# A change to a kernel

A Trainium2 kernel in raw Bass. Each change is traced through the code before it is run; then its result is given, and at the end why.

## The inputs

From the reference program:

~~~python
kernel_name = 'mk_prb_d1_jaxref_r2_8f7a01'
_drawn_inputs = setup_inputs
def setup_inputs(seed: int=0):
    np.random.seed(seed)
    _w = jnp.asarray
    def _L0_attn_setup():
        import jax, jax.numpy as jnp
        import numpy as np
        import math
        N_HEADS = 16
        DIM = 512
        B, S = (2, 1024)
        def _split_heads(x, n_heads):
            b, s, d = x.shape
            dh = d // n_heads
            return x.reshape(b, s, n_heads, dh).transpose(0, 2, 1, 3)
        key = jax.random.key(seed)
        ks = jax.random.split(key, 9)
        std = 0.02
        inp = {'query': jax.random.normal(ks[0], (B, S, DIM), dtype=jnp.float32), 'mask': jnp.ones((B, S), dtype=jnp.int64), 'q_w': jax.random.normal(ks[1], (DIM, DIM), dtype=jnp.float32) * std, 'q_b': jnp.zeros((DIM,), dtype=jnp.float32), 'k_w': jax.random.normal(ks[2], (DIM, DIM), dtype=jnp.float32) * std, 'k_b': jnp.zeros((DIM,), dtype=jnp.float32), 'v_w': jax.random.normal(ks[3], (DIM, DIM), dtype=jnp.float32) * std, 'v_b': jnp.zeros((DIM,), dtype=jnp.float32), 'out_w': jax.random.normal(ks[4], (DIM, DIM), dtype=jnp.float32) * std, 'out_b': jnp.zeros((DIM,), dtype=jnp.float32)}
        return inp
    _L0_attn_in = _L0_attn_setup()
    def _L0_ffn_setup():
        import jax, jax.numpy as jnp
        import numpy as np
        D_MODEL = 512
        key = jax.random.key(seed)
        k_x, k_w, k_a1, k_a2 = jax.random.split(key, 4)
        x = jax.random.normal(k_x, (4, 1024, D_MODEL), dtype=jnp.float32)
        weight = jax.random.normal(k_w, (D_MODEL, D_MODEL), dtype=jnp.float32) * 0.02
        aux_weight1 = jax.random.normal(k_a1, (D_MODEL, D_MODEL), dtype=jnp.float32) * 0.02
        aux_weight2 = jax.random.normal(k_a2, (D_MODEL, D_MODEL), dtype=jnp.float32) * 0.02
        bias = jnp.zeros((D_MODEL,), dtype=jnp.float32)
        return {'x': x, 'weight': weight, 'aux_weight1': aux_weight1, 'aux_weight2': aux_weight2, 'bias': bias}
    _L0_ffn_in = _L0_ffn_setup()
    _d = {'L0_attn_query': _L0_attn_in['query'], 'L0_attn_mask': _L0_attn_in['mask'], 'L0_attn_q_w': _L0_attn_in['q_w'], 'L0_attn_q_b': _L0_attn_in['q_b'], 'L0_attn_k_w': _L0_attn_in['k_w'], 'L0_attn_k_b': _L0_attn_in['k_b'], 'L0_attn_v_w': _L0_attn_in['v_w'], 'L0_attn_v_b': _L0_attn_in['v_b'], 'L0_attn_out_w': _L0_attn_in['out_w'], 'L0_attn_out_b': _L0_attn_in['out_b'], 'L0_ffn_weight': _L0_ffn_in['weight'], 'L0_ffn_aux_weight1': _L0_ffn_in['aux_weight1'], 'L0_ffn_aux_weight2': _L0_ffn_in['aux_weight2'], 'L0_ffn_bias': _L0_ffn_in['bias']}
    _x0 = _d['L0_attn_query']
    _d['L0_attn_query'] = jax.random.normal(jax.random.fold_in(jax.random.key(seed), 1), (4, 2048, 512), dtype=_x0.dtype)
    del _x0
    return _d
def setup_inputs(seed=0):
    import zlib
    import numpy as np
    out = dict(_drawn_inputs(seed))
    spreads = {'L0_attn_q_b': (0.0, 0.8),
     'L0_attn_k_b': (0.0, 2.0),
     'L0_attn_v_b': (0.0, 0.315),
     'L0_attn_out_b': (0.0, 0.1),
     'L0_ffn_bias': (0.0, 0.1)}
    factors = {'L0_attn_q_w': 8.0, 'L0_attn_k_w': 8.0, 'L0_attn_v_w': 8.0}
    for name, (base, spread) in spreads.items():
        noise = np.random.default_rng([zlib.crc32(name.encode()), seed]).standard_normal(out[name].shape)
        drawn = base * np.exp(spread * noise) if base else spread * noise
        out[name] = jnp.asarray(drawn.astype(out[name].dtype))
    for name, factor in factors.items():
        out[name] = (out[name] * factor).astype(out[name].dtype)
    return out
~~~

## The kernel

This version passes the check below. Parts that the changes do not touch are left out, as marked.

~~~python
from contextlib import ExitStack
import concourse.bass as bass
from concourse import mybir
F32 = mybir.dt.float32
F32R = mybir.dt.float32r
ACT = mybir.ActivationFunctionType
ALU = mybir.AluOpType
AX = mybir.AxisListType
P = 128
BATCH, SEQ, DIM = 4, 2048, 512
HEADS = 16
DH = DIM // HEADS
CT = DIM // P
BLK = 512
JT = BLK // P
BLOCKS = BATCH * SEQ // BLK
# ... lines 17 to 19 left out
DMA = 16
PRIME = 16
KT = SEQ // P
QT = SEQ // P
QB = SEQ // BLK
ALL_HEADS = BATCH * HEADS
GROUP = 4
ROWS = 3 * DH
MROW = ROWS
SM_BANKS, ST_BANKS = 4, 3
UNITS = KT * QB
PER_TILE = UNITS // KT
AHEAD = 4
# ... lines 33 to 37 left out
LOAD_AT = [6, 7, 9, 10, 12, 13, 15]
CHAINS = [[0, 2, 5, 8, 10, 13]]
MERGE_AFTER = 0
POOL_TILES = [kt for kt in range(KT) if not any(kt in tiles for tiles in CHAINS)]
POOL_ADDS = len(POOL_TILES) - 1
JOINED = len(CHAINS[0]) * DMA
JOIN_AFTER = {1: 2, 3: 3, 5: 4, 7: 5}
SLOT = {kt: i % 7 for i, kt in enumerate([*range(1, 13), 14, 15])} | {13: 7}
# ... lines 46 to 51 stand in the diff
    slot = SM_TURN.index(what) - SM_BANKS
    while SM_TURN[slot] is None:
        slot -= SM_BANKS
    return SM_TURN[slot], int(slot < 0)
def st_slot(u):
    return u + (u >= 22) + (u >= 44)
def st_place(u):
# ... lines 59 to 64 stand in the diff
def tile_before(kt):
    same = [t for t in SLOT if SLOT[t] == SLOT[kt]]
    i = same.index(kt)
    return same[i - 1], int(i == 0)
def build_weights(nc, x, w, dram, keep, first):
    with ExitStack() as own:
        sb = lambda name, shape, dt=F32: own.enter_context(nc.sbuf_tensor(name, shape, dt))
        sem = lambda name: own.enter_context(nc.semaphore(name))
# ... lines 73 to 75 left out
        o_hi, o_lo = tiled(first["q_stack"]), tiled(first["k_stack"])
        bank = own.enter_context(nc.psum_tensor("w_bank", [P, 8, BLK], F32))
        loaded = {n: sem(f"loaded_{n}") for n in raw}
        ident_ready, bank_ready, high_ready, bank_free = sem("ident_ready"), sem("bank_ready"), sem("high_ready"), sem("bank_free")
        small_loaded, wo_stored = sem("small_loaded"), sem("wo_stored")
        loaded["x"] = sem("loaded_x")
# ... lines 82 to 131 left out
        def _(dve):
            x_in, stats, mean_var, rstd = keep["x_in"], keep["stats"], keep["mean_var"], keep["rstd"]
# ... lines 134 to 146 left out
                    last = nc.vector.tensor_scalar(keep["xn"][:, j], x_in[:, j], mean_var[:, j, 0:1], rstd[:, j:j + 1],
                                                   ALU.subtract, ALU.mult)
# ... lines 149 to 193 left out
def load_v(eng, dram, h, v_pair, loaded):
    v_rows = dram["v"][bass.ds((h // HEADS) * SEQ, SEQ), bass.ds((h % HEADS) * DH, 2 * DH)]
    eng.dma_start(v_pair[:], v_rows.rearrange("(t p) d -> p t d", p=P)).then_inc(loaded, DMA)
def load_head(eng, dram, h, q_stack, k_stack, loaded):
    for i in range(len(PARTS)):
        load_part(eng, dram, h, i, q_stack, k_stack, loaded)
def build_project(nc, x, dram, keep, first):
    with ExitStack() as own:
        sb = lambda name, shape, dt=F32: own.enter_context(nc.sbuf_tensor(name, shape, dt))
        sem = lambda name: own.enter_context(nc.semaphore(name))
        x_in = [keep["x_in"], sb("x_in1", [P, JT, DIM])]
        stats, mean_var, rstd, xn = keep["stats"], keep["mean_var"], keep["rstd"], keep["xn"]
        xt_hi = [keep["xt_hi"], sb("xt_hi1", [P, CT, BLK], F32R)]
        xt_lo = [keep["xt_lo"], sb("xt_lo1", [P, CT, BLK], F32R)]
        qk_hi, qk_lo = sb("qk_hi", [P, 2, CT, BLK], F32R), sb("qk_lo", [P, 2, CT, BLK], F32R)
        v_out, y_out = sb("v_out", [P, JT, DIM]), sb("y_out", [P, JT, DIM])
        turned = own.enter_context(nc.psum_tensor("turned", [P, CT, BLK], F32))
        RING = 4
        proj = own.enter_context(nc.psum_tensor("proj", [P, RING, BLK], F32))
        x_loaded = [sem("x_loaded0"), sem("x_loaded1")]
        stats_ready, mean_ready, var_ready, rstd_ready = sem("stats_ready"), sem("mean_ready"), sem("var_ready"), sem("rstd_ready")
        xn_ready, turned_ready, xt_hi_ready, xt_lo_ready = sem("xn_ready"), sem("turned_ready"), sem("xt_hi_ready"), sem("xt_lo_ready")
# ... lines 216 to 226 stand in the diff
                    body(i * 2 + par, par, True)
            for par in range(2):
                body(BLOCKS - 2 + par, par, par == 0 or not ahead)
        block = own.enter_context(nc.Block())
        @block.sync
        def _(sp):
            tokens = lambda t, n: t[bass.ds(n * BLK, BLK), :].rearrange("(j p) c -> p j c", p=P)
            channels = lambda t, n: t[bass.ds((n // TB) * DIM, DIM), bass.ds((n % TB) * BLK, BLK)].rearrange(
                "(g p) t -> p g t", p=P)
            sp.sem_inc(x_loaded[0], PRIME)
            sp.sem_inc(x_loaded[1], PRIME)
            for s in (*qk_stored, v_stored, y_stored):
                sp.sem_inc(s, PRIME)
            sp.sem_inc(x_loaded[0], DMA)
            sp.dma_start(x_in[1][:], tokens(x, 1)).then_inc(x_loaded[1], DMA)
            def body(n, par, ahead):
                for t, names in enumerate((("q_hi", "q_lo"), ("k_hi", "k_lo"))):
# ... lines 244 to 255 stand in the diff
                if ahead:
                    sp.dma_start(x_in[par][:], tokens(x, n + 2)).then_inc(x_loaded[par], DMA)
            with sp.Fori(0, BLOCKS // 2 - 1) as i:
                for par in range(2):
                    body(i * 2 + par, par, True)
            for s in qk_stored:
                sp.wait_ge(s, PRIME + 2 * DMA * TB)
# ... lines 263 to 274 stand in the diff
                pool.wait_ge(var_ready, n + 1)
                nc.gpsimd.tensor_tensor(rstd[:], rstd[:], keep["power"][:], ALU.pow).then_inc(rstd_ready, 1)
# ... lines 277 to 282 stand in the diff
                    pool.wait_ge(half_y, n * JT + j + 1)
                    nc.gpsimd.tensor_tensor(y_out[:, j], y_out[:, j], keep["row_bias"][:, 2], ALU.add).then_inc(y_ready, 1)
            pool.sem_inc(rstd_ready, 1)
            for i, stack in enumerate((first["k_stack"], first["k_stack1"])):
                nc.gpsimd.memset(stack[MROW:MROW + 1, :].bitcast(F32), 1.0).then_inc(ones_ready, 1)
                pool.wait_ge(ones_ready, i + 1)
            pairs(pool, body, True)
        @block.scalar
        def _(act):
            act.sem_inc(hi_ready, PRIME)
            def turn_high(n, par):
                for c in range(CT):
                    act.wait_ge(turned_ready, n * CT + c + 1)
                    nc.scalar.activation(xt_hi[par][:, c], turned[:, c], ACT.Copy).then_inc(xt_hi_ready, 1)
            def body(n, par, ahead):
                for t in range(2):
                    act.wait_ge(qk_stored[t], PRIME + n * (2 * DMA))
                    for g in range(CT):
                        u = t * CT + g
                        act.wait_ge(proj_ready, n * UNITS + u + 1)
                        nc.scalar.activation(qk_hi[:, t, g], proj[:, u % RING], ACT.Identity,
                                             bias=keep["qk_bias"][:, t, g:g + 1]).then_inc(hi_ready, 1)
# ... lines 305 to 311 stand in the diff
        @block.vector
        def _(dve):
            dve.sem_inc(proj_free, PRIME)
            dve.sem_inc(xn_ready, PRIME)
# ... lines 316 to 320 left out
            def aggregate(n):
# ... lines 322 to 325 left out
                nc.vector.tensor_scalar(rstd[:], mean_var[:, :, 1], EPS, None, ALU.add).then_inc(var_ready, 1)
            def normalize(n, par):
                dve.wait_ge(rstd_ready, n + 1)
                for j in range(JT):
                    last = nc.vector.tensor_scalar(xn[:, j], x_in[par][:, j], mean_var[:, j, 0:1], rstd[:, j:j + 1],
                                                   ALU.subtract, ALU.mult)
                last.then_inc(xn_ready, 1)
            def turn_low(n, par):
                for c in range(CT):
# ... lines 335 to 357 stand in the diff
                    dve.wait_ge(hi_ready, PRIME + n * (2 * CT) + u + 1)
                    nc.vector.scalar_tensor_tensor(qk_lo[:, t, g], proj[:, u % RING], keep["qk_bias"][:, t, g:g + 1],
                                                   qk_hi[:, t, g].bitcast(F32), ALU.add,
                                                   ALU.subtract).then_inc(proj_free, 1)
                    if u == CT and ahead:
                        aggregate(n + 1)
                    if u == CT + 1 and ahead:
# ... lines 365 to 388 stand in the diff
                dve.sem_inc(s, 1)
            pairs(dve, body, True)
        @block.tensor
        def _(pe):
            w_hi, w_lo = keep["w_hi"], keep["w_lo"]
            def turn(n, par):
                pe.wait_ge(xn_ready, PRIME + n + 1)
                for c in range(CT):
                    for j in range(JT):
# ... lines 398 to 413 stand in the diff
                pe.wait_ge(xt_lo_ready, n * CT + CT)
                x_hi = lambda c: xt_hi[par][:, c]
# ... lines 416 to 423 stand in the diff
                if ahead:
# ... lines 425 to 432 stand in the diff
                                 lambda c: w_lo[:, 2 + t, c]).then_inc(proj_ready, 1)
            pe.sem_inc(turned_ready, CT)
            pairs(pe, body, True)
def build_attend(nc, dram, out, first):
    with ExitStack() as own:
# ... lines 438 to 452 stand in the diff
        ctx_out = [sb(f"ctx_out{s}", [P, BLK]) for s in range(2)]
        st_bank = ps("st_bank", [P, ST_BANKS, BLK])
        sm_bank = ps("sm_bank", [P, SM_BANKS, BLK])
# ... lines 456 to 464 stand in the diff
        join_due, joined = sem("join_due"), [sem("joined0"), sem("joined1")]
        pool_added, sums_ready, recip_ready, context_ready = sem("pool_added"), sem("sums_ready"), sem("recip_ready"), sem("context_ready")
        pv_copied, sums_copied = sem("pv_copied"), sem("sums_copied")
        context_stored = [sem("context_stored0"), sem("context_stored1")]
        wo_hi, wo_lo = sb("wo_hi_sb", [P, CT, DIM], F32R), sb("wo_lo_sb", [P, CT, DIM], F32R)
# ... lines 470 to 476 left out
        w_loaded = sem("wo_loaded")
        ctx_loaded, y_loaded = [sem("ctx_loaded0"), sem("ctx_loaded1")], [sem("y_loaded0"), sem("y_loaded1")]
        hi_ready, lo_ready, bank_ready, res_ready = sem("ctx_hi_ready"), sem("ctx_lo_ready"), sem("out_bank_ready"), sem("res_ready")
        stored = [sem("stored0"), sem("stored1")]
        HEAD_DMAS = len(PARTS)
        CTX_DMAS = QB
        def heads(eng, body, extra=0):
# ... lines 484 to 500 left out
        block = own.enter_context(nc.Block())
        @block.sync
# ... lines 503 to 510 stand in the diff
            def store(h, r):
                sp.wait_ge(context_ready, PRIME + h + 1)
                for q in range(QB):
                    sp.dma_start(dram["ctx"][bass.ds(h * DH, DH), q * BLK:(q + 1) * BLK],
                                 ctx_out[r % 2][q * DH:(q + 1) * DH, :]).then_inc(context_stored[r % 2], DMA)
# ... lines 516 to 518 left out
            tokens = lambda t, n: t[bass.ds(n * BLK, BLK), :].rearrange("(j p) c -> p j c", p=P)
            def load_y(n, par):
                sp.dma_start(y_in[par], tokens(dram["y"], n)).then_inc(y_loaded[par], DMA)
            def store_result(n, par):
                if isinstance(n, int) and n == BLOCKS - 1:
                    for j in range(JT):
                        sp.wait_ge(res_ready, PRIME + n * JT + j + 1)
                        sp.dma_start(tokens(out, n)[:, j], res[par][:, j]).then_inc(stored[par], DMA)
# ... lines 527 to 535 stand in the diff
                    for n in range(2):
                        sp.wait_ge(lo_ready, n + 1)
                        load_context(n + 2, n)
                    sp.wait_ge(tile_used, PRIME + h * KT + KT)
                    load_y(1, 1)
                    store_result(0, 0)
                    load_y(2, 0)
                    store_result(1, 1)
                    load_y(3, 1)
                if more >= 2:
                    load_row(following + 1, (r + 2) % GROUP)
                if more == 1:
                    sp.wait_ge(sums_ready, PRIME + h + 1)
# ... lines 549 to 554 stand in the diff
                        load_context(n, n)
            heads(sp, body)
            for s in context_stored:
                sp.wait_ge(s, PRIME + CTX_DMAS * DMA * ALL_HEADS // 2)
            def output(n, par, ahead):
# ... lines 560 to 566 left out
            sp.wait_ge(stored[0], PRIME + DMA * BLOCKS // 2)
            sp.wait_ge(stored[1], PRIME + DMA * BLOCKS // 2 + (JT - 1) * DMA)
        @block.gpsimd
# ... lines 570 to 578 stand in the diff
                    pool.wait_ge(sums_ready, PRIME + h - 1)
                pool.wait_ge(probs_ready, PRIME + h * UNITS + QB * (kt + 1))
                one = tile_at(r, POOL_TILES[0]) if i == 0 else total
                if i:
                    pool.wait_ge(pool_added, PRIME + h * POOL_ADDS + i)
                nc.gpsimd.tensor_tensor(total[:], one[:], tile_at(r, kt)[:], ALU.add).then_inc(pool_added, 1)
            def join(h, r, j):
                pool.wait_ge(probs_ready, PRIME + h * UNITS + QB * (CHAINS[0][j] + 1))
                if j == 1:
                    pool.wait_ge(tile_used, PRIME + h * KT + CHAINS[0][0] + 1)
                if j > 1 or not (isinstance(h, int) and h < 2):
                    pool.wait_ge(joined[r % 2], landed(h, j - 1))
                pool.sem_inc(join_due, 1)
                nc.gpsimd.dma_start(dma_sum[r % 2][:], tile_at(r, CHAINS[0][j])[:],
                                    accum_op=ALU.add).then_inc(joined[r % 2], DMA)
# ... lines 594 to 611 left out
            def body(h, r, more, following):
                for i in range(POOL_ADDS):
                    if i == SCALE_ADD:
                        scale(h, r)
                    if more >= 1:
                        sum_up(following, (r + 1) % GROUP, i)
                    if i == MERGE_AFTER:
                        merge(h, r)
            heads(pool, body)
        @block.scalar
        def _(act):
# ... lines 623 to 646 left out
            def high(n, par):
                act.wait_ge(ctx_loaded[par], (n // 2) * DMA + DMA)
                act.wait_ge(res_ready, PRIME + n * JT - JT)
                nc.scalar.activation(ctx_hi[par], ctx_in[par], ACT.Copy).then_inc(hi_ready, 1)
            def load(h, r, i):
                if i < len(PARTS):
                    load_part(act, dram, h, i, q_st[r], k_st[r], head_loaded[r])
                elif r % 2:
# ... lines 655 to 660 stand in the diff
                for kt in range(CUT, KT):
                    exps(h, r, kt)
                    if kt in LOAD_AT and more >= GROUP - 1:
                        load(h + GROUP - 1, (r + GROUP - 1) % GROUP, LOAD_AT.index(kt))
                if more:
                    for kt in range(CUT):
                        exps(following, (r + 1) % GROUP, kt)
                        if kt == 1:
                            copy_pv(h, r)
                        if kt in LOAD_AT and more >= GROUP:
                            load(h + GROUP, r, LOAD_AT.index(kt))
                        if kt == CUT - 1:
                            copy_sums(h, r)
                else:
                    copy_pv(h, r)
                    high(2, 0)
                    copy_sums(h, r)
# ... lines 678 to 681 left out
        def _(dve):
# ... lines 683 to 685 left out
            def negate(s):
                dve.wait_ge(turned_ready, s + 1)
                nc.vector.tensor_scalar(max_row[:], turn_bank, -1.0, None,
                                        ALU.mult).then_inc(max_row_ready, 1)
# ... lines 690 to 696 left out
            def maxima(s, k, units, sums_of):
                if units:
                    if k == 0:
                        dve.wait_ge(row_max_ready, PRIME + s)
                    dve.wait_ge(max_scores_ready, s * UNITS + k + 1)
                    nc.vector.tensor_reduce(part_max[:, k:k + 1], sm_bank[:, sm_place(k)], AX.X,
                                            ALU.max).then_inc(max_scores_read, 1)
                if k in RECIPS and sums_of is not None:
                    recip(*sums_of, RECIPS.index(k))
            def begin(s, units=True, new=True, sums_of=None):
                for k in range(BEGIN):
                    if k == TURN_UNIT and new:
                        negate(s - 1)
                    maxima(s, k, units, sums_of)
            def rest(s, units=True, sums_of=None):
                for k in range(BEGIN, UNITS):
                    maxima(s, k, units, sums_of)
                if units:
# ... lines 715 to 721 stand in the diff
                dve.wait_ge(hi_ready, n + 1)
                nc.vector.tensor_tensor(ctx_lo[par], ctx_in[par], ctx_hi[par].bitcast(F32),
                                        ALU.subtract).then_inc(lo_ready, 1)
            def results(n, par):
                dve.wait_ge(y_loaded[par], (n // 2) * DMA + DMA)
                dve.wait_ge(stored[par], PRIME + (n // 2) * DMA)
                for j in range(JT):
                    dve.wait_ge(bank_ready, n * JT + j + 1)
                    nc.vector.tensor_tensor(res[par][:, j], out_banks[j], y_in[par][:, j],
                                            ALU.add).then_inc(res_ready, 1)
            def high(n, par):
                dve.wait_ge(tile_used, PRIME + ALL_HEADS * KT - KT)
                dve.wait_ge(ctx_loaded[par], DMA)
                nc.vector.tensor_copy(ctx_hi[par], ctx_in[par]).then_inc(hi_ready, 1)
            def body(h, r, more, following):
                if more == 0:
                    for n in range(2):
                        high(n, n)
                        low(n, n)
                    dve.wait_ge(tile_used, PRIME + h * KT + KT)
                    dve.wait_ge(pool_added, PRIME + h * POOL_ADDS + adds_after(RESULT_TILES[1]))
                    results(0, 0)
                    low(2, 0)
                    results(1, 1)
                    for piece in range(len(RECIPS)):
                        recip(h, r, piece)
                else:
                    rest(following + 1, units=more >= 2, sums_of=(h, r))
                    begin(following + 2, units=more >= 3, new=more >= 2, sums_of=(h, r))
# ... lines 751 to 757 left out
        def _(pe):
# ... lines 759 to 761 left out
            def max_scores(s, r, k):
                q, b = divmod(k, QB)
                if k == 0:
                    pe.wait_ge(head_loaded[r], PRIME + (s // GROUP) * (HEAD_DMAS * DMA) + HEAD_DMAS * DMA)
                old, back = sm_before(k)
                if old == "max":
                    pe.wait_ge(max_row_ready, s)
                elif old == "sum":
                    pe.wait_ge(sums_copied, PRIME + s - 1)
                else:
                    pe.wait_ge(max_scores_read, PRIME + s * UNITS - back * UNITS + old + 1)
                nc.tensor.matmul(sm_bank[:, sm_place(k)], q_st[r][0:ROWS, q * P:(q + 1) * P],
                                 k_st[r][0:ROWS, b * BLK:(b + 1) * BLK], start=True,
                                 stop=True).then_inc(max_scores_ready, 1)
            def turn_max(s, s_next=True):
                pe.wait_ge(row_max_ready, PRIME + s + 1)
                if s_next:
                    pe.wait_ge(max_scores_read, PRIME + s * UNITS + UNITS + sm_before("max")[0] + 1)
                nc.tensor.transpose(turn_bank, row_max[:], ident[:]).then_inc(turned_ready, 1)
# ... lines 781 to 793 left out
            def use(h, r, kt):
                if kt == 0:
                    pe.wait_ge(pv_copied, PRIME + h)
                    if r % 2 == 0:
                        pe.wait_ge(v_loaded[r // 2], PRIME + (h // GROUP) * DMA + DMA)
                pe.wait_ge(probs_ready, PRIME + h * UNITS + QB * (kt + 1))
                tile = tile_at(r, kt)
                spread(pv_bank, v_sb[r // 2][:, kt, (r % 2) * DH:(r % 2 + 1) * DH], tile, kt == 0, kt == KT - 1).then_inc(tile_used, 1)
            def add_up(h, r, more):
                if more >= 2:
                    pe.wait_ge(max_scores_read, PRIME + h * UNITS + 2 * UNITS + sm_before("sum")[0] + 1)
                pe.wait_ge(joined[r % 2], landed(h, len(CHAINS[0])))
                spread(sum_bank, ones[:], dma_sum[r % 2], True, True).then_inc(sums_ready, 1)
            def both_scores(h, r, kt, following, more):
                if kt < KT - AHEAD:
                    s, ahead, k0 = following, 1, PER_TILE * (kt + AHEAD)
                else:
                    s, ahead, k0 = following + 1, 2, PER_TILE * (kt - KT + AHEAD)
                if k0 == TURN_UNIT and more >= 1:
                    turn_max(following, more >= 2)
                for q in range(QB):
# ... lines 815 to 822 stand in the diff
                if p:
                    use(0, 0, 2 * p - 2)
                    use(0, 0, 2 * p - 1)
            def body(h, r, more, following, to_turn):
                r1 = (r + 1) % GROUP
                for p in range(CUT // 2, KT // 2):
                    both_scores(h, r, 2 * p, to_turn, more)
                    both_scores(h, r, 2 * p + 1, to_turn, more)
                    use(h, r, 2 * p - 2)
                    use(h, r, 2 * p - 1)
                if more >= 1:
                    for p in range(CUT // 2):
                        both_scores(following, r1, 2 * p, to_turn + 1, more - 1)
                        both_scores(following, r1, 2 * p + 1, to_turn + 1, more - 1)
                        if p == 0:
                            use(h, r, KT - 2)
                            use(h, r, KT - 1)
                        else:
                            use(following, r1, 2 * p - 2)
                            use(following, r1, 2 * p - 1)
                        if p == CUT // 2 - 1:
                            add_up(h, r, more)
                else:
                    use(h, r, KT - 2)
                    use(h, r, KT - 1)
            def output(n, par, ahead):
                pe.wait_ge(lo_ready, n + 1)
                for j in range(JT):
                    pe.wait_ge(res_ready, PRIME + n * JT + j - JT + 1)
# ... lines 852 to 858 stand in the diff
            output(0, 0, True)
            output(1, 1, True)
            add_up(ALL_HEADS - 1, (ALL_HEADS - 1) % GROUP, 0)
            block_pairs(pe, output)
def build_program(nc, x, w, out):
    x, out = x.flatten_outer_dims(), out.flatten_outer_dims()
    scratch = lambda name, shape: nc.dram_tensor(name, shape, F32, kind="Internal").ap()
    dram = {n: scratch(f"s_{n}", [BATCH * DIM, SEQ]) for n in ("q_hi", "q_lo", "k_hi", "k_lo", "ctx")}
    dram |= {n: scratch(f"s_{n}", [BATCH * SEQ, DIM]) for n in ("v", "y")}
    dram |= {n: scratch(f"s_{n}", [DIM, DIM]) for n in ("wo_hi", "wo_lo")}
    with ExitStack() as outer, ExitStack() as ctx:
        sb = lambda name, shape, dt=F32: outer.enter_context(nc.sbuf_tensor(name, shape, dt))
        first = {
            "q_stack": sb("q_stack0", [P, SEQ], F32R), "k_stack": sb("k_stack0", [P, SEQ], F32R),
            "loaded": outer.enter_context(nc.semaphore("head_loaded0")),
            "part_max": sb("part_max", [P, UNITS]), "row_max": sb("row_max", [P, QT]),
# ... lines 875 to 889 stand in the diff
        ctx.close()
        build_attend(nc, dram, out, first)
_NAMES = {
# ... lines 893 to 911 left out
~~~

## The check

Each version is built for the chip and then run in the instruction-level simulator with its race detector on. The run must end, and the outputs must be finite and agree with the reference within bounds. A version can fail by a data race, a semaphore race, a deadlock, NaN or inf, wrong values, a read of memory that it has not written, or a refusal by the build. The simulator fills memory that was never written with NaN and refuses most reads of bytes that still belong to an earlier tile.

## Change 1, to the kernel above

~~~diff
--- before.py
+++ after.py
@@ -46,6 +46,21 @@
 SCALE_ADD = 8
 RESULT_TILES = [9, 11]
 SM_TURN = [*range(TURN_UNIT), "max", *range(TURN_UNIT, SUM_UNIT), "sum", *range(SUM_UNIT, UNITS), None, None]
+MAX_FROM = 10
+TURN_AT = 13
+BLOCK_UNITS = 2 * CT + 2 * JT
+HEAD_MAXIMA = UNITS + AHEAD * PER_TILE
+def early_maxima(n, u):
+    if not isinstance(n, int) or n < BLOCKS - 2:
+        return range(0)
+    if n == BLOCKS - 2:
+        return range(4 * (u - MAX_FROM), 4 * (u - MAX_FROM) + 4) if u >= MAX_FROM else range(0)
+    first = 4 * (BLOCK_UNITS - MAX_FROM) + 4 * min(u, 2 * CT) + 3 * max(u - 2 * CT, 0)
+    return range(first, first + (4 if u < 2 * CT else 3))
+TURN_SLOT = early_maxima(BLOCKS - 1, TURN_AT)[0]
+V_STORED, Y_STORED = PRIME + DMA * BLOCKS, PRIME + DMA * (BLOCKS - 1) + JT * DMA
+def early_slot(k):
+    return k + (k >= TURN_SLOT)
 def sm_place(what):
     return SM_TURN.index(what) % SM_BANKS
 def sm_before(what):
@@ -59,6 +74,7 @@
     return st_slot(u) % ST_BANKS
 def st_units_before(u):
     return next(v for v in range(u - 1, u - UNITS, -1) if st_place(v % UNITS) == st_place(u)) + 1
+assert early_maxima(BLOCKS - 1, BLOCK_UNITS - 1)[-1] == HEAD_MAXIMA - 1 and UNITS < TURN_SLOT
 assert UNITS == 64 and len(SM_TURN) % SM_BANKS == 0 and st_slot(UNITS - 1) == 65
 def adds_after(kt):
     return max(1, POOL_TILES.index(kt))
@@ -216,11 +232,18 @@
         proj_ready, hi_ready, proj_free = sem("proj_ready"), sem("hi_ready"), sem("proj_free")
         tanh_ready, half_y, y_ready = sem("tanh_ready"), sem("half_y"), sem("y_ready")
         qk_stored = [sem("q_stored"), sem("k_stored")]
-        v_stored, y_stored = sem("v_stored"), sem("y_stored")
+        v_stored, y_stored = first["v_stored"], first["y_stored"]
         max_ready, max_read, row_ready = sem("max_ready0"), sem("max_read0"), sem("row_ready0")
-        HEAD_UNITS, BESIDE = KT * QB, (KT * QB + AHEAD * PER_TILE) // (2 * CT + 2 * JT)
+        row_turned, row_negated = sem("row_turned0"), sem("row_negated0")
+        HEAD_UNITS = KT * QB
         ones_ready = sem("ones_ready")
         UNITS = 2 * CT + 2 * JT
+        def y_first(n):
+            return isinstance(n, int) and n == BLOCKS - 1
+        def v_unit(n):
+            return 2 * CT + JT * y_first(n)
+        def y_unit(n):
+            return 2 * CT + JT * (not y_first(n))
         def pairs(eng, body, ahead):
             with eng.Fori(0, BLOCKS // 2 - 1) as i:
                 for par in range(2):
@@ -244,12 +267,18 @@
                     sp.wait_ge(proj_free, PRIME + n * UNITS + CT * (t + 1))
                     sp.dma_start(channels(dram[names[0]], n), qk_hi[:, t].bitcast(F32)).then_inc(qk_stored[t], DMA)
                     sp.dma_start(channels(dram[names[1]], n), qk_lo[:, t].bitcast(F32)).then_inc(qk_stored[t], DMA)
-                sp.wait_ge(proj_free, PRIME + n * UNITS + 2 * CT + JT)
-                sp.dma_start(tokens(dram["v"], n), v_out[:]).then_inc(v_stored, DMA)
-                if isinstance(n, int) and n == BLOCKS - 1:
+                if not y_first(n):
+                    sp.wait_ge(proj_free, PRIME + n * UNITS + v_unit(n) + JT)
+                    sp.dma_start(tokens(dram["v"], n), v_out[:]).then_inc(v_stored, DMA)
+                if y_first(n):
                     for j in range(JT):
                         sp.wait_ge(y_ready, n * JT + j + 1)
                         sp.dma_start(tokens(dram["y"], n)[:, j], y_out[:, j]).then_inc(y_stored, DMA)
+                    sp.wait_ge(row_negated, 1)
+                    sp.dma_start(first["q_stack"][MROW:MROW + 1, :].bitcast(F32),
+                                 first["max_row"][:].bitcast(F32)).then_inc(first["row_loaded"], DMA)
+                    sp.wait_ge(proj_free, PRIME + n * UNITS + v_unit(n) + JT)
+                    sp.dma_start(tokens(dram["v"], n), v_out[:]).then_inc(v_stored, DMA)
                 else:
                     sp.wait_ge(y_ready, n * JT + JT)
                     sp.dma_start(tokens(dram["y"], n), y_out[:]).then_inc(y_stored, DMA)
@@ -263,12 +292,12 @@
             sp.wait_ge(v_stored, PRIME + DMA * TB)
             load_head(sp, dram, 0, first["q_stack"], first["k_stack"], first["loaded"])
             load_head(sp, dram, 1, first["q_stack1"], first["k_stack1"], first["loaded1"])
-            for par in range(2):
-                body(BLOCKS - 2 + par, par, False)
+            body(BLOCKS - 2, 0, False)
+            load_head(sp, dram, 2, first["q_stack2"], first["k_stack2"], first["loaded2"])
+            load_v(sp, dram, 0, first["v_pairs"][:, 0], first["v_loaded"])
+            body(BLOCKS - 1, 1, False)
             for s in qk_stored:
                 sp.wait_ge(s, PRIME + 2 * DMA * BLOCKS)
-            sp.wait_ge(v_stored, PRIME + DMA * BLOCKS)
-            sp.wait_ge(y_stored, PRIME + DMA * (BLOCKS - 1) + JT * DMA)
         @block.gpsimd
         def _(pool):
             def deviation(n, par):
@@ -277,6 +306,10 @@
             def body(n, par, ahead):
                 if ahead:
                     deviation(n + 1, 1 - par)
+                else:
+                    pool.wait_ge(y_ready, n * JT)
+                    nc.gpsimd.memset(first["k_stack2"][MROW:MROW + 1, :].bitcast(F32), 1.0).then_inc(ones_ready, 1)
+                    pool.wait_ge(ones_ready, 3)
                 for j in range(JT):
                     pool.wait_ge(tanh_ready, n * JT + j + 1)
                     nc.gpsimd.tensor_tensor(y_out[:, j], y_out[:, j], x_in[par][:, j], ALU.add).then_inc(half_y, 1)
@@ -305,7 +338,7 @@
                 if ahead:
                     turn_high(n + 1, 1 - par)
                 for j in range(JT):
-                    act.wait_ge(proj_free, PRIME + n * UNITS + 2 * CT + JT + j + 1)
+                    act.wait_ge(proj_free, PRIME + n * UNITS + y_unit(n) + j + 1)
                     nc.scalar.activation(y_out[:, j], y_out[:, j], ACT.Tanh).then_inc(tanh_ready, 1)
             act.sem_inc(xt_hi_ready, CT)
             pairs(act, body, True)
@@ -335,23 +368,46 @@
                     dve.wait_ge(xt_hi_ready, n * CT + c + 1)
                     nc.vector.tensor_tensor(xt_lo[par][:, c], turned[:, c], xt_hi[par][:, c].bitcast(F32),
                                             ALU.subtract).then_inc(xt_lo_ready, 1)
-            def maxima(u):
-                for k in range(BESIDE * u, BESIDE * u + BESIDE):
+            def maxima(n, u):
+                for k in early_maxima(n, u):
                     dve.wait_ge(max_ready, k + 1)
                     if k == HEAD_UNITS:
                         dve.wait_ge(row_ready, 1)
                     column = k % HEAD_UNITS
-                    nc.vector.tensor_reduce(first["part_max"][:, column:column + 1], turned[:, k % CT], AX.X,
+                    nc.vector.tensor_reduce(first["part_max"][:, column:column + 1], turned[:, early_slot(k) % CT], AX.X,
                                             ALU.max).then_inc(max_read, 1)
                     if k == HEAD_UNITS - 1:
                         dve.wait_ge(max_read, HEAD_UNITS)
                         nc.vector.tensor_reduce(first["row_max"][:], first["part_max"][:].rearrange("p (q b) -> p q b", b=QB),
                                                 AX.X, ALU.max).then_inc(row_ready, 1)
+                if not isinstance(n, int) or n < BLOCKS - 1:
+                    return
+                if u == TURN_AT:
+                    dve.wait_ge(row_turned, 1)
+                    nc.vector.tensor_scalar(first["max_row"][:], turned[0:QT, TURN_SLOT % CT, 0:P], -1.0, None,
+                                            ALU.mult).then_inc(row_negated, 1)
+            def v_sums(n):
+                for j in range(JT):
+                    if j == 0:
+                        dve.wait_ge(v_stored, PRIME + n * DMA)
+                    u = v_unit(n) + j
+                    maxima(n, u)
+                    dve.wait_ge(proj_ready, n * UNITS + u + 1)
+                    nc.vector.tensor_tensor(v_out[:, j], proj[:, u % RING], keep["row_bias"][:, 0],
+                                            ALU.add).then_inc(proj_free, 1)
+            def y_sums(n):
+                for j in range(JT):
+                    if j == 0:
+                        dve.wait_ge(y_stored, PRIME + n * DMA)
+                    u = y_unit(n) + j
+                    maxima(n, u)
+                    dve.wait_ge(proj_ready, n * UNITS + u + 1)
+                    nc.vector.tensor_tensor(y_out[:, j], proj[:, u % RING], keep["row_bias"][:, 1],
+                                            ALU.add).then_inc(proj_free, 1)
             def body(n, par, ahead):
                 for u in range(2 * CT):
                     t, g = divmod(u, CT)
-                    if not ahead:
-                        maxima(u)
+                    maxima(n, u)
                     if u == CT and ahead:
                         moments(n + 1, 1 - par)
                         dve.wait_ge(stats_ready, n + 2)
@@ -365,24 +421,8 @@
                         normalize(n + 1, 1 - par)
                 if ahead:
                     turn_low(n + 1, 1 - par)
-                for j in range(JT):
-                    if j == 0:
-                        dve.wait_ge(v_stored, PRIME + n * DMA)
-                    u = 2 * CT + j
-                    if not ahead:
-                        maxima(u)
-                    dve.wait_ge(proj_ready, n * UNITS + u + 1)
-                    nc.vector.tensor_tensor(v_out[:, j], proj[:, u % RING], keep["row_bias"][:, 0],
-                                            ALU.add).then_inc(proj_free, 1)
-                for j in range(JT):
-                    if j == 0:
-                        dve.wait_ge(y_stored, PRIME + n * DMA)
-                    u = 2 * CT + JT + j
-                    if not ahead:
-                        maxima(u)
-                    dve.wait_ge(proj_ready, n * UNITS + u + 1)
-                    nc.vector.tensor_tensor(y_out[:, j], proj[:, u % RING], keep["row_bias"][:, 1],
-                                            ALU.add).then_inc(proj_free, 1)
+                for part in ((y_sums, v_sums) if y_first(n) else (v_sums, y_sums)):
+                    part(n)
             dve.sem_inc(xn_ready, 1)
             dve.sem_inc(xt_lo_ready, CT)
             for s in (stats_ready, mean_ready, var_ready):
@@ -398,16 +438,26 @@
                         last = nc.tensor.transpose(turned[:, c, j * P:(j + 1) * P], xn[:, j, c * P:(c + 1) * P],
                                                    keep["ident"][:])
                     last.then_inc(turned_ready, 1)
-            def max_scores(u):
-                for k in range(BESIDE * u, BESIDE * u + BESIDE):
+            def max_scores(n, u):
+                if isinstance(n, int) and n == BLOCKS - 1 and u == TURN_AT:
+                    pe.wait_ge(row_ready, 1)
+                    pe.wait_ge(max_read, TURN_SLOT - CT + 1)
+                    nc.tensor.transpose(turned[0:QT, TURN_SLOT % CT, 0:P], first["row_max"][:],
+                                        keep["ident"][:]).then_inc(row_turned, 1)
+                for k in early_maxima(n, u):
                     head, place = divmod(k, HEAD_UNITS)
                     if place == 0:
                         pe.wait_ge(first[("loaded", "loaded1")[head]], len(PARTS) * DMA)
                     queries, keys = (("q_stack", "k_stack"), ("q_stack1", "k_stack1"))[head]
                     q, b = divmod(place, QB)
-                    if k >= CT:
-                        pe.wait_ge(max_read, k - CT + 1)
-                    nc.tensor.matmul(turned[:, k % CT], first[queries][0:ROWS, q * P:(q + 1) * P],
+                    slot = early_slot(k) - CT
+                    if slot < 0:
+                        pe.wait_ge(xt_lo_ready, (BLOCKS - 1) * CT + k + 1)
+                    elif slot == TURN_SLOT:
+                        pe.wait_ge(row_negated, 1)
+                    else:
+                        pe.wait_ge(max_read, slot + 1 - (slot > TURN_SLOT))
+                    nc.tensor.matmul(turned[:, early_slot(k) % CT], first[queries][0:ROWS, q * P:(q + 1) * P],
                                      first[keys][0:ROWS, b * BLK:(b + 1) * BLK], start=True,
                                      stop=True).then_inc(max_ready, 1)
             def body(n, par, ahead):
@@ -416,8 +466,7 @@
                 x_lo = lambda c: xt_lo[par][:, c]
                 for u in range(2 * CT):
                     t, g = divmod(u, CT)
-                    if not ahead:
-                        max_scores(u)
+                    max_scores(n, u)
                     pe.wait_ge(proj_free, PRIME + n * UNITS + u - RING + 1)
                     three_passes(nc, proj[:, u % RING], lambda c: w_hi[:, t, c, g * P:(g + 1) * P],
                                  lambda c: w_lo[:, t, c, g * P:(g + 1) * P], x_hi, x_lo).then_inc(proj_ready, 1)
@@ -425,8 +474,9 @@
                     turn(n + 1, 1 - par)
                 for u in range(2 * CT, UNITS):
                     t, j = divmod(u - 2 * CT, JT)
-                    if not ahead:
-                        max_scores(u)
+                    if y_first(n):
+                        t = 1 - t
+                    max_scores(n, u)
                     pe.wait_ge(proj_free, PRIME + n * UNITS + u - RING + 1)
                     three_passes(nc, proj[:, u % RING], lambda c: x_hi(c)[:, j * P:(j + 1) * P],
                                  lambda c: x_lo(c)[:, j * P:(j + 1) * P], lambda c: w_hi[:, 2 + t, c],
@@ -438,15 +488,15 @@
         sb = lambda name, shape, dt=F32: own.enter_context(nc.sbuf_tensor(name, shape, dt))
         ps = lambda name, shape: own.enter_context(nc.psum_tensor(name, shape, F32))
         sem = lambda name: own.enter_context(nc.semaphore(name))
-        q_st = [first["q_stack"], first["q_stack1"]] + [sb(f"q_stack{r}", [P, SEQ], F32R) for r in range(2, GROUP)]
-        k_st = [first["k_stack"], first["k_stack1"]] + [sb(f"k_stack{r}", [P, SEQ], F32R) for r in range(2, GROUP)]
-        v_sb = [sb(f"v_pair{s}", [P, KT, 2 * DH]) for s in range(2)]
+        q_st = [first["q_stack"], first["q_stack1"], first["q_stack2"]] + [sb("q_stack3", [P, SEQ], F32R)]
+        k_st = [first["k_stack"], first["k_stack1"], first["k_stack2"]] + [sb("k_stack3", [P, SEQ], F32R)]
+        v_sb = [first["v_pairs"][:, s] for s in range(2)]
         probs = [sb(f"probs{s}", [P, SEQ]) for s in range(max(SLOT.values()) + 1)]
         pool_sum = [sb(f"pool_sum{s}", [P, SEQ]) for s in range(2)]
         dma_sum = [sb(f"dma_sum{s}", [P, SEQ]) for s in range(2)]
         ones, ident = first["ones"], first["ident"]
         part_max, row_max = first["part_max"], first["row_max"]
-        max_row = sb("max_row", [QT, P], F32R)
+        max_row = first["max_row"]
         pv_copy = [sb(f"pv_copy{s}", [P, BLK]) for s in range(2)]
         sum_copy = [sb(f"sum_copy{s}", [P, BLK]) for s in range(2)]
         ratio = sb("ratio", [P, BLK])
@@ -456,9 +506,9 @@
         pv_bank = ps("pv_bank", [P, BLK])
         sum_bank, turn_bank = sm_bank[:, sm_place("sum")], sm_bank[0:QT, sm_place("max"), 0:P]
         consts_ready = sem("consts_ready")
-        head_loaded = [first["loaded"], first["loaded1"]] + [sem(f"head_loaded{r}") for r in range(2, GROUP)]
-        v_loaded = [sem("v_loaded0"), sem("v_loaded1")]
-        row_loaded = [sem(f"row_loaded{r}") for r in range(GROUP)]
+        head_loaded = [first["loaded"], first["loaded1"], first["loaded2"], sem("head_loaded3")]
+        v_loaded = [first["v_loaded"], sem("v_loaded1")]
+        row_loaded = [first["row_loaded"]] + [sem(f"row_loaded{r}") for r in range(1, GROUP)]
         scores_ready, probs_ready, tile_used = sem("scores_ready"), sem("probs_ready"), sem("tile_used")
         max_scores_ready, max_scores_read = sem("max_scores_ready"), sem("max_scores_read")
         row_max_ready, turned_ready, max_row_ready = sem("row_max_ready"), sem("max_turned"), sem("max_row_ready")
@@ -503,8 +553,6 @@
         def _(sp):
             for s in (*head_loaded, *v_loaded, *row_loaded, *context_stored, *stored):
                 sp.sem_inc(s, PRIME)
-            def load(h, r):
-                load_head(sp, dram, h, q_st[r], k_st[r], head_loaded[r])
             def load_row(h, r):
                 sp.wait_ge(max_row_ready, h + 1)
                 sp.dma_start(q_st[r][MROW:MROW + 1, :].bitcast(F32), max_row[:].bitcast(F32)).then_inc(row_loaded[r], DMA)
@@ -527,9 +575,6 @@
                 else:
                     sp.wait_ge(res_ready, PRIME + n * JT + JT)
                     sp.dma_start(tokens(out, n), res[par]).then_inc(stored[par], DMA)
-            load_v(sp, dram, 0, v_sb[0], v_loaded[0])
-            load_row(0, 0)
-            load(2, 2)
             load_row(1, 1)
             def body(h, r, more, following):
                 if more == 0:
@@ -549,6 +594,8 @@
                     load_y(0, 0)
                 store(h, r)
                 if more == 2:
+                    sp.wait_ge(first["v_stored"], V_STORED)
+                    sp.wait_ge(first["y_stored"], Y_STORED)
                     sp.dma_start(wo_hi[:].bitcast(F32), dram["wo_hi"].rearrange("(r p) c -> p r c", p=P)).then_inc(w_loaded, DMA)
                     sp.dma_start(wo_lo[:].bitcast(F32), dram["wo_lo"].rearrange("(r p) c -> p r c", p=P)).then_inc(w_loaded, DMA)
                     for n in range(2):
@@ -570,9 +617,8 @@
         def _(pool):
             pool.sem_inc(pool_added, PRIME)
             pool.sem_inc(context_ready, PRIME)
-            for r in range(2, GROUP):
-                nc.gpsimd.memset(k_st[r][MROW:MROW + 1, :].bitcast(F32), 1.0).then_inc(consts_ready, 1)
-                pool.wait_ge(consts_ready, r - 1)
+            nc.gpsimd.memset(k_st[3][MROW:MROW + 1, :].bitcast(F32), 1.0).then_inc(consts_ready, 1)
+            pool.wait_ge(consts_ready, 1)
             def add(h, r, i):
                 total, kt = pool_sum[r % 2], POOL_TILES[i + 1]
                 if i == 0:
@@ -655,6 +701,8 @@
                     load_v(act, dram, h - 1, v_sb[r // 2], v_loaded[r // 2])
             for kt in range(CUT):
                 exps(0, 0, kt)
+                if kt == LOAD_AT[0]:
+                    act.wait_ge(first["v_stored"], V_STORED)
                 if kt in LOAD_AT:
                     load(GROUP - 1, GROUP - 1, LOAD_AT.index(kt))
             def body(h, r, more, following):
@@ -715,7 +763,7 @@
                     dve.wait_ge(max_scores_read, PRIME + s * UNITS + UNITS)
                     nc.vector.tensor_reduce(row_max[:], part_max[:].rearrange("p (q b) -> p q b", b=QB), AX.X,
                                             ALU.max).then_inc(row_max_ready, 1)
-            negate(0)
+            dve.sem_inc(max_row_ready, 1)
             rest(1)
             begin(2)
             def low(n, par):
@@ -815,8 +863,7 @@
                     if more >= ahead:
                         max_scores(s, (r + ahead) % GROUP, k0 + q)
                     scores(h, r, kt, q)
-            turn_max(0, False)
-            pe.wait_ge(max_row_ready, 1)
+            pe.sem_inc(turned_ready, 1)
             for p in range(CUT // 2):
                 both_scores(0, 0, 2 * p, 1, 2)
                 both_scores(0, 0, 2 * p + 1, 1, 2)
@@ -852,7 +899,7 @@
                     three_passes(nc, out_banks[j], lambda c: ctx_hi[par][:, c, j * P:(j + 1) * P],
                                  lambda c: ctx_lo[par][:, c, j * P:(j + 1) * P], lambda c: wo_hi[:, c],
                                  lambda c: wo_lo[:, c]).then_inc(bank_ready, 1)
-            pe.wait_ge(consts_ready, GROUP - 2)
+            pe.wait_ge(consts_ready, 1)
             heads(pe, body, extra=1)
             pe.wait_ge(w_loaded, 2 * DMA)
             pe.wait_ge(max_row_ready, ALL_HEADS)
@@ -875,15 +922,24 @@
             "ident": sb("ident", [P, P]), "ones": sb("ones", [P, DH]),
             "q_stack1": sb("q_stack1", [P, SEQ], F32R), "k_stack1": sb("k_stack1", [P, SEQ], F32R),
             "loaded1": outer.enter_context(nc.semaphore("head_loaded1")),
+            "q_stack2": sb("q_stack2", [P, SEQ], F32R), "k_stack2": sb("k_stack2", [P, SEQ], F32R),
+            "v_pairs": sb("v_pairs", [P, 2, KT, 2 * DH]), "max_row": sb("max_row", [QT, P], F32R),
+            "loaded2": outer.enter_context(nc.semaphore("head_loaded2")),
+            "v_loaded": outer.enter_context(nc.semaphore("v_loaded0")),
+            "row_loaded": outer.enter_context(nc.semaphore("row_loaded0")),
+            "v_stored": outer.enter_context(nc.semaphore("v_stored")),
+            "y_stored": outer.enter_context(nc.semaphore("y_stored")),
         }
         sb = lambda name, shape, dt=F32: ctx.enter_context(nc.sbuf_tensor(name, shape, dt))
         keep = {
             "ident": first["ident"], "ones": first["ones"], "power": sb("power", [P, JT]),
             "qk_bias": sb("qk_bias", [P, 2, CT]), "row_bias": sb("row_bias", [P, 3, DIM]),
             "w_hi": sb("w_hi", [P, 4, CT, DIM], F32R), "w_lo": sb("w_lo", [P, 4, CT, DIM], F32R),
-            "x_in": sb("x_in0", [P, JT, DIM]), "xn": sb("xn", [P, JT, DIM]),
+            "x_in": sb("x_in0", [P, JT, DIM]),
+            "xn": first["v_pairs"][:].rearrange("p s (j t) d -> p (s j) (t d)", j=JT // 2),
             "stats": sb("stats", [P, JT, 6]), "mean_var": sb("mean_var", [P, JT, 2]), "rstd": sb("rstd", [P, JT]),
-            "xt_hi": sb("xt_hi0", [P, CT, BLK], F32R), "xt_lo": sb("xt_lo0", [P, CT, BLK], F32R),
+            "xt_hi": first["q_stack2"][:].rearrange("p (c t) -> p c t", c=CT),
+            "xt_lo": first["k_stack2"][:].rearrange("p (c t) -> p c t", c=CT),
         }
         build_weights(nc, x, w, dram, keep, first)
         build_project(nc, x, dram, keep, first)
~~~

### Trace

1. Diff in order.
   - Constants: `early_maxima`, `TURN_SLOT`, `early_slot`, `V_STORED`, `Y_STORED`, and an assert.
   - Project setup: `v_stored` and `y_stored` become outer semaphores; `row_turned` and `row_negated` are added; `y_first`, `v_unit`, `y_unit`.
   - Project sp: block 15 stores y, then the max row, then v; head 2 and v pair 0 are loaded between blocks 14 and 15; two closing waits are removed.
   - Pool: memset of `k_stack2` row 96 in block 15. Act: tanh waits by `y_unit`.
   - DVE and PE: maxima of head 0 and part of head 1 start in block 14; transpose and negate in `turned`; y before v in block 15.
   - Attend: buffers and semaphores from `first`; `load_v`, `load_row(0,0)`, `load(2,2)`, `negate(0)`, `turn_max(0, False)` and `max_row_ready` wait removed; waits on V_STORED and Y_STORED added.
   - Program: outer `q_stack2`, `k_stack2`, `v_pairs`, `max_row`; `xn`, `xt_hi`, `xt_lo` become views of them.

2. Counts of `early_maxima`. Block 14: u=10 gives 0..3, u=15 gives 20..23. Block 15: u=0 gives 24..27, u=7 gives 52..55, u=8 gives 56..58, u=10 gives 62..64, u=13 gives 71..73, u=15 gives 77..79. The set is 0..79 without a gap, HEAD_MAXIMA = 64+16 = 80, and TURN_SLOT = 71 > 64. The assert holds. The old code did 5 x 16 = 80 too, so attend's primed counts still match.

3. Can k=0..3 overwrite `turned` while block 15's transposes are still being read? PE runs `turn(15)` before u=8 of block 14, and maxima begin at u=10. For slot-4 < 0, PE waits `xt_lo_ready >= 60+k+1`. The semaphore starts with 4 for block 0 and each block adds 4, so 60+k+1 is block 15's channel k. DVE's subtraction of that bank is done then, and it had waited for Act's copy. Closed by `pe.wait_ge(xt_lo_ready, (BLOCKS - 1) * CT + k + 1)`.

4. Ring of four banks. k=4 waits `max_read >= 1`, k=24 waits 21. At u=13 the transpose uses slot 71, bank 3, whose earlier user is k=67: wait 68. k=71,72,73 take slots 72,73,74 (banks 0,1,2), waiting 69,70,71. k=74 takes slot 75, bank 3, with slot-4 = 71, so it waits `row_negated`. k=75 has predecessor slot 72, which is k=71: wait 72+1-1 = 72. k=79, slot 80, predecessor slot 76 = k 75: wait 76. All counts are exact, and PE and DVE never share a bank unordered.

5. Deadlock? DVE does k=62..64 at u=10, reduces `row_max` after `max_read` 64, and k=64 waits `row_ready` before it overwrites column 0. PE's u=13 needs `row_ready` and reads through k=67, which DVE does at u=11 before that unit's projection. PE issues transpose, 71..73, then projection 13. DVE at u=13 reads 71..73, waits `row_turned`, negates. PE at u=14 then needs `row_negated`, which depends on nothing later. `loaded` and `loaded1` come from sp after block 13, with no dependence on block 14. No cycle.

6. Order of y and v in block 15. PE sets `t = 1 - t`, so units 8..11 use weight 3 (y) and 12..15 weight 2 (v). DVE runs `y_sums` with u=8..11, then `v_sums` with 12..15. Act waits 16+240+8+j+1. sp waits y pieces 61..64, then `row_negated` (u=13), then v at 16+240+12+4. `y_sums(15)` waits `y_stored` 16+240, met by block 14's store that sp issued earlier. Symbolic n keeps the old order. The numbers agree.

7. Aliases. `xt_hi[0]` is `q_stack2`, `xt_lo[0]` is `k_stack2`, last used in block 14. sp loads head 2 after `y_ready` 60. That chain runs Pool, Act, DVE's unit 15, PE's last matmul of block 14; the Trainium skill's tensor-engine page says that matmuls complete in program order. Block 15 uses the other pair. Pool's memset of row 96 waits the same 60, and the loads fill 96 rows, 0..95. Does `load_v` overwrite `xn` under a transpose? `turn(15)` precedes unit 8 of block 14 on PE, and DVE's `turn_low(15)` waits on its results. Shapes: [2,16,64] viewed as (2·2) x (8·64) = 4 x 512, contiguous; 2048 splits into 4 x 512. Sound.

8. What went with the removed closing waits? `v_out` and `y_out` are freed while their last stores may still be reading. If the allocator stacks in order, offsets from the end of the outer tensors are: keep 80064, `x_in1` to 88256, xt pair to 104640, `qk_hi` to 121024, `qk_lo` to 137408, `v_out` to 145600, `y_out` to 153792. Attend: q/k stack 3 to 16384, eight probs to 81920, pool_sum to 98304, dma_sum to 114688, copies to 122880, ratio to 124928, `ctx_out` to 129024, `wo_hi` to 137216, `wo_lo` to 145408. Only `wo_lo` of the printed tensors meets `v_out`. It is loaded after `sp.wait_ge(first["v_stored"], V_STORED)` and the matching Y_STORED wait. The qk stores are still waited for at project's end. Lines 470 to 476 are left out.

9. DRAM readers of those stores. Values: V_STORED = 16+256 = 272, Y_STORED = 16+240+64 = 320, equal to all increments. `load_y` comes after `more == 2`. Act waits V_STORED at kt 6 before its first load. CUT is left out; the wait runs in the same branch position as the first prologue load. `load_v` of pair 0 reads batch 0, waited at PRIME+64.

10. Space in bytes, project. Outer: 6·8192 + 8192 + 256 + 64 + 512 + 128 + 512 = 58816. Keep 80064, own 73728. Sum 212608, against about 212,800; before it was 212096. Padding two 16-byte tensors to 32 adds 32. It fits, with about 200 bytes to spare.

11. Attend's replaced handshake. `pe.sem_inc(turned_ready, 1)` and `dve.sem_inc(max_row_ready, 1)` stand for head 0; `negate(1)` waits 2, `load_row(1,1)` waits 2, and a `"max"` predecessor for s=2 waits 2. The removed PE wait guarded a turn bank that attend no longer writes for head 0. `row_max` is rewritten only by DVE, which waited `row_turned` in project. `row_loaded[0]`, `head_loaded[2]` and `v_loaded[0]` total PRIME plus the full DMA counts, so a wait is met only by all of them. `consts_ready` gets one increment and is awaited at 1. The first later write of `max_row` is `negate(1)`, behind `turn_max(1)` on PE; the scores lines that hold the row wait are left out, and this order is not altered by the moved load.

12. New operands: the transpose of `row_max` [128,16] into 16 x 128 PSUM, and a VectorE multiply from one PSUM input to SBUF, match the forms that `turn_max` and `negate` use. The destination is fully written before it is read.

13. Weighing: no fault was found. The riskiest access is the freed `v_out` under its last store, closed by the V_STORED wait ahead of the `wo` loads; after it comes the space, with about 200 bytes left. The version is expected to pass.

Verdict before the run: it passes the check (chance of passing: 82 in 100).

### Result

The version passed the check. It also gave the right result on a Trainium2 chip.

## Why change 1 passed

A near version failed with a data race:

~~~text
RaceCondition: Serialization hazard (Pool instruction with Q7 core 0 writing SBUF partitions 96-111 then Pool instruction with Q7 core 6 writing SBUF partitions 96-111): the earlier instruction is Pool instruction #157 and engine Pool is only synchronized with Pool instructions through #156 when the current instruction issues; two Q7 cores both reading, or both writing, the same 16 SBUF partitions at the same time can corrupt data and hang the Pool engine (seen on trn2 hardware). Make the Pool engine wait for the earlier instruction's completion before it issues the current one.
Earlier instruction:
[cut]
~~~

From that version to this one:

~~~diff
--- before.py
+++ after.py
@@ -619,4 +619,5 @@
             pool.sem_inc(context_ready, PRIME)
             nc.gpsimd.memset(k_st[3][MROW:MROW + 1, :].bitcast(F32), 1.0).then_inc(consts_ready, 1)
+            pool.wait_ge(consts_ready, 1)
             def add(h, r, i):
                 total, kt = pool_sum[r % 2], POOL_TILES[i + 1]
~~~

The easiest place to break was the rewritten constant setup of the attend Pool stream. The old loop followed each memset with `pool.wait_ge(consts_ready, r - 1)`. The change leaves one memset of `k_st[3][MROW:MROW + 1, :]`, and `pool.wait_ge(consts_ready, 1)` after it keeps it right.

MROW is 96, and a Pool compute instruction counts its cores from the operand's start partition, so core 0 writes that row. An instruction starting at partition 0 gives partitions 96 to 111 to core 6. The message prints exactly that pair of writes, with Pool synchronized only through #156 when the later instruction issues. The memset is likely #157; the later one is likely the first `tensor_tensor` into `pool_sum`.

The near version differs only by this wait. `pe.wait_ge(consts_ready, 1)` stood there too, yet holds only PE. The add's own `probs_ready` wait is no substitute: the message shows #157 still unsynchronized.

The rule comes from the message; the Trainium skill's GPSIMD page likewise says that consecutive Pool instructions are no barrier between cores. In project, the new memset of `k_stack2` has both sides closed: `pool.wait_ge(y_ready, n * JT)` before it and `pool.wait_ge(ones_ready, 3)` after it. The near version on a chip: not run.

The trace in hindsight. The recounts hold: 80 maxima, `TURN_SLOT` 71, V_STORED 272, Y_STORED 320, 212608 bytes against about 212,800. Steps 3 to 5 close the `turned` ring, step 6 settles the order of y and v, and step 7 closes the aliases. The real risk was passed over: step 11 says only "`consts_ready` gets one increment and is awaited at 1", without asking why Pool waits on its own memset, and step 7 orders the other memset against loads, not against neighbouring Pool instructions. Step 8 rests on an assumed stacking order and on tensors left out, and step 9's place for the Act wait on an unprinted CUT; step 10 guesses the padding. The pass settles that the build found room and that the checker saw no race over the freed `v_out` and `y_out`; it does not prove the assumed offsets.

To carry over. When a change rewrites a Pool memset that starts at a partition other than 0, check that Pool itself waits for its completion before a Pool instruction with another start partition writes the same 16 partitions; another engine's wait on that semaphore does not by itself order Pool.
